# Completion tracking for the self-attention dense-weight slices in a fused perceiver layer (cross-attention, self-attention, mixture of experts)

A Trainium2 kernel in raw Bass, reviewed for correctness before it was run.

## The reference

~~~python
import numpy as np
import jax
import jax.numpy as jnp
def _softmax(x, axis=-1):
    return jax.nn.softmax(x, axis=axis)
def _gelu(x):
    return jax.nn.gelu(x, approximate=True)
def _silu(x):
    return jax.nn.silu(x)
def _sigmoid(x):
    return jax.nn.sigmoid(x)
def _layernorm(x, axis=-1, eps=1e-05):
    m = jnp.mean(x, axis=axis, keepdims=True)
    v = jnp.var(x, axis=axis, keepdims=True)
    return (x - m) / jnp.sqrt(v + eps)
def _scatter_add(tgt, idx, src, axis=0):
    return tgt.at[idx].add(src)
def _segment_sum(src, seg, n):
    return jax.ops.segment_sum(src, seg, n)
kernel_name = 'mk_perceiver_d1_seqx_r8_eabc8b'
def setup_inputs(seed: int=0):
    np.random.seed(seed)
    _w = jnp.asarray
    def _rec_inputs():
        import jax
        import jax.numpy as jnp
        _rk = jax.random.key(seed)
        x = -0.0003929 + 0.9999 * jax.random.normal(jax.random.fold_in(_rk, 1), (2, 128, 256), jnp.float32)
        _lenS = 128 - jax.random.randint(jax.random.fold_in(_rk, 7), (2,), 0, max(1, 128 // 4) + 1, jnp.int32)
        _lenS2 = 2048 - jax.random.randint(jax.random.fold_in(_rk, 8), (2,), 0, max(1, 2048 // 4) + 1, jnp.int32)
        _ctx_1024P = jax.random.normal(jax.random.fold_in(_rk, 11), (2, 16, 128), jnp.float32)
        _ctx_1024c = jax.random.dirichlet(jax.random.fold_in(_rk, 511), 0.3 * jnp.ones((16,), jnp.float32), (2, 2048))
        _ctx_1024t = jnp.einsum('bsk,bkd->bsd', _ctx_1024c, _ctx_1024P)
        _ctx_1024t = _ctx_1024t * jax.lax.rsqrt(jnp.mean(jnp.square(_ctx_1024t)) + 1e-12) * 0.953939
        ctx_1024 = -0.000494167 + 1.00018 * (_ctx_1024t + 0.3 * jax.random.normal(jax.random.fold_in(_rk, 611), (2, 2048, 128), jnp.float32))
        _validS = jnp.arange(128)[None, :] < _lenS[:, None]
        _validS2 = jnp.arange(2048)[None, :] < _lenS2[:, None]
        _causal = jnp.tril(jnp.ones((128, 128), dtype=bool))
        mask_BxS2_bf1 = jnp.ones((2, 2048), dtype=bool)
        return (x, ctx_1024, mask_BxS2_bf1)
    x, ctx_1024, mask_BxS2_bf1 = _rec_inputs()
    def _L0_xattn_setup():
        import jax, jax.numpy as jnp
        import numpy as np
        N_HEADS = 16
        N_KV_HEADS = 8
        HEAD_DIM = 128
        D_TEXT = 256
        D_VISION = 128
        GROUPS = N_HEADS // N_KV_HEADS
        key = jax.random.key(seed)
        ks = jax.random.split(key, 6)
        B, T_text, T_vis = (4, 256, 72)
        text_hidden = jax.random.normal(ks[0], (B, T_text, D_TEXT), dtype=jnp.float32)
        vision_tokens = jax.random.normal(ks[1], (B, T_vis, D_VISION), dtype=jnp.float32)
        vision_mask = jnp.ones((B, T_vis), dtype=bool)
        s = 0.02
        Wq = jax.random.normal(ks[2], (D_TEXT, N_HEADS * HEAD_DIM), dtype=jnp.float32) * s
        Wk = jax.random.normal(ks[3], (D_VISION, N_KV_HEADS * HEAD_DIM), dtype=jnp.float32) * s
        Wv = jax.random.normal(ks[4], (D_VISION, N_KV_HEADS * HEAD_DIM), dtype=jnp.float32) * s
        Wo = jax.random.normal(ks[5], (N_HEADS * HEAD_DIM, D_TEXT), dtype=jnp.float32) * s
        return {'text_hidden': text_hidden, 'vision_tokens': vision_tokens, 'vision_mask': vision_mask, 'Wq': Wq, 'Wk': Wk, 'Wv': Wv, 'Wo': Wo}
    _L0_xattn_all = _L0_xattn_setup()
    _L0_xattn_in = {k: v for k, v in _L0_xattn_all.items() if k in ('Wq', 'Wk', 'Wv', 'Wo')}
    del _L0_xattn_all
    def _L0_attn_setup():
        import jax, jax.numpy as jnp
        import numpy as np
        B, SQ, HIDDEN = (2, 256, 256)
        HEADS, GROUPS, KVC = (16, 4, 128)
        HPG = HEADS // GROUPS
        LAYER_INDEX = 1
        SCALE = KVC ** (-0.5)
        key = jax.random.key(seed)
        k1, k2, k3, k4 = jax.random.split(key, 4)
        return {'x': jax.random.normal(k1, (B, SQ, HIDDEN), jnp.float32), 'w_q': jax.random.normal(k2, (HIDDEN, HEADS * KVC), jnp.float32) * 0.02, 'w_kv': jax.random.normal(k3, (HIDDEN, 2 * GROUPS * KVC), jnp.float32) * 0.02, 'w_dense': jax.random.normal(k4, (HEADS * KVC, HIDDEN), jnp.float32) * 0.02}
    _L0_attn_all = _L0_attn_setup()
    _L0_attn_in = {k: v for k, v in _L0_attn_all.items() if k in ('w_q', 'w_kv', 'w_dense')}
    del _L0_attn_all
    def _L0_ffn_setup():
        import jax, jax.numpy as jnp
        import numpy as np
        B, S, H = (1, 128, 256)
        F = 128
        E = 16
        K = 2
        NS = 1
        ROUTE_SCALE = 1.0
        key = jax.random.key(seed)
        ks = jax.random.split(key, 8)
        def w(k, shape, fan_in):
            return jax.random.normal(k, shape, jnp.float32) * fan_in ** (-0.5)
        return {'hidden_states': jax.random.normal(ks[0], (B, S, H), jnp.float32), 'gate_w': w(ks[1], (H, E), H), 'expert_bias': jnp.zeros((E,), jnp.float32), 'shared_gate_w': w(ks[2], (H, F * NS), H), 'shared_up_w': w(ks[3], (H, F * NS), H), 'shared_down_w': w(ks[4], (F * NS, H), F * NS), 'experts_gate_up': w(ks[5], (E, H, 2 * F), H), 'experts_down': w(ks[6], (E, F, H), F)}
    _L0_ffn_all = _L0_ffn_setup()
    _L0_ffn_in = {k: v for k, v in _L0_ffn_all.items() if k in ('gate_w', 'expert_bias', 'shared_gate_w', 'shared_up_w', 'shared_down_w', 'experts_gate_up', 'experts_down')}
    del _L0_ffn_all
    return {'x': x, 'ctx_1024': ctx_1024, 'mask_BxS2_bf1': mask_BxS2_bf1, 'L0_xattn_Wq': _L0_xattn_in['Wq'], 'L0_xattn_Wk': _L0_xattn_in['Wk'], 'L0_xattn_Wv': _L0_xattn_in['Wv'], 'L0_xattn_Wo': _L0_xattn_in['Wo'], 'L0_attn_w_q': _L0_attn_in['w_q'], 'L0_attn_w_kv': _L0_attn_in['w_kv'], 'L0_attn_w_dense': _L0_attn_in['w_dense'], 'L0_ffn_gate_w': _L0_ffn_in['gate_w'], 'L0_ffn_expert_bias': _L0_ffn_in['expert_bias'], 'L0_ffn_shared_gate_w': _L0_ffn_in['shared_gate_w'], 'L0_ffn_shared_up_w': _L0_ffn_in['shared_up_w'], 'L0_ffn_shared_down_w': _L0_ffn_in['shared_down_w'], 'L0_ffn_experts_gate_up': _L0_ffn_in['experts_gate_up'], 'L0_ffn_experts_down': _L0_ffn_in['experts_down']}
def reference(x, ctx_1024, mask_BxS2_bf1, L0_xattn_Wq, L0_xattn_Wk, L0_xattn_Wv, L0_xattn_Wo, L0_attn_w_q, L0_attn_w_kv, L0_attn_w_dense, L0_ffn_gate_w, L0_ffn_expert_bias, L0_ffn_shared_gate_w, L0_ffn_shared_up_w, L0_ffn_shared_down_w, L0_ffn_experts_gate_up, L0_ffn_experts_down):
    import jax
    import jax.numpy as jnp
    def _L0_xattn_ref(text_hidden, vision_tokens, vision_mask, Wq, Wk, Wv, Wo):
        import jax, jax.numpy as jnp
        import numpy as np
        N_HEADS = 16
        N_KV_HEADS = 8
        HEAD_DIM = 128
        D_TEXT = 256
        D_VISION = 128
        GROUPS = N_HEADS // N_KV_HEADS
        B, T_text, _ = text_hidden.shape
        T_vis = vision_tokens.shape[1]
        scale = jnp.float32(np.sqrt(HEAD_DIM))
        q = (text_hidden @ Wq).reshape(B, T_text, N_HEADS, HEAD_DIM).transpose(0, 2, 1, 3)
        k = (vision_tokens @ Wk).reshape(B, T_vis, N_KV_HEADS, HEAD_DIM).transpose(0, 2, 1, 3)
        v = (vision_tokens @ Wv).reshape(B, T_vis, N_KV_HEADS, HEAD_DIM).transpose(0, 2, 1, 3)
        k = jnp.repeat(k, GROUPS, axis=1)
        v = jnp.repeat(v, GROUPS, axis=1)
        scores = jnp.einsum('bhtd,bhsd->bhts', q, k) / scale
        mask = vision_mask[:, None, None, :]
        scores = jnp.where(mask, scores, -jnp.inf)
        attn = jax.nn.softmax(scores, axis=-1)
        attn = jnp.nan_to_num(attn, nan=0.0)
        out = jnp.einsum('bhts,bhsd->bhtd', attn, v)
        out = out.transpose(0, 2, 1, 3).reshape(B, T_text, N_HEADS * HEAD_DIM)
        return out @ Wo
    def _L0_attn_ref(x, w_q, w_kv, w_dense):
        import jax, jax.numpy as jnp
        import numpy as np
        B, SQ, HIDDEN = (2, 256, 256)
        HEADS, GROUPS, KVC = (16, 4, 128)
        HPG = HEADS // GROUPS
        LAYER_INDEX = 1
        SCALE = KVC ** (-0.5)
        b, sq, _ = x.shape
        sk = sq
        q = jnp.einsum('bsh,he->bse', x, w_q).reshape(b, sq, GROUPS, HPG, KVC)
        kv = jnp.einsum('bsh,he->bse', x, w_kv)
        k, v = jnp.split(kv, 2, axis=-1)
        k = k.reshape(b, sk, GROUPS, KVC)
        v = v.reshape(b, sk, GROUPS, KVC)
        scores = jnp.einsum('bqgpd,bkgd->bgqpk', q, k) * (SCALE / LAYER_INDEX)
        scores = scores.astype(jnp.float32) * LAYER_INDEX
        causal = jnp.arange(sq)[:, None] >= jnp.arange(sk)[None, :]
        scores = jnp.where(causal[None, None, :, None, :], scores, -jnp.inf)
        probs = jax.nn.softmax(scores, axis=-1).astype(x.dtype)
        ctx = jnp.einsum('bgqpk,bkgd->bqgpd', probs, v).reshape(b, sq, HEADS * KVC)
        return jnp.einsum('bse,eh->bsh', ctx, w_dense)
    def _L0_ffn_ref(hidden_states, gate_w, expert_bias, shared_gate_w, shared_up_w, shared_down_w, experts_gate_up, experts_down):
        import jax, jax.numpy as jnp
        import numpy as np
        B, S, H = (1, 128, 256)
        F = 128
        E = 16
        K = 2
        NS = 1
        ROUTE_SCALE = 1.0
        b, s, h = hidden_states.shape
        x = hidden_states.reshape(-1, h)
        T = x.shape[0]
        router_logits = (x @ gate_w).astype(jnp.float32)
        scores = jax.nn.sigmoid(router_logits)
        _, selected = jax.lax.top_k(scores + expert_bias[None, :], K)
        top_scores = jnp.take_along_axis(scores, selected, axis=1)
        top_scores = top_scores / (top_scores.sum(-1, keepdims=True) + 1e-20)
        top_scores = top_scores * ROUTE_SCALE
        shared = jax.nn.silu(x @ shared_gate_w) * (x @ shared_up_w) @ shared_down_w
        comb = jnp.zeros((T, E), jnp.float32).at[jnp.arange(T)[:, None], selected].add(top_scores)
        routed = jnp.zeros_like(x)
        for e in range(E):
            gu = x @ experts_gate_up[e]
            g, u = jnp.split(gu, 2, axis=-1)
            routed = routed + comb[:, e:e + 1] * (jax.nn.silu(g) * u @ experts_down[e])
        return (shared + routed).reshape(b, s, h)
    x = x + _L0_xattn_ref(_layernorm(x, axis=-1), ctx_1024, mask_BxS2_bf1, L0_xattn_Wq, L0_xattn_Wk, L0_xattn_Wv, L0_xattn_Wo)
    x = x + _L0_attn_ref(_layernorm(x, axis=-1), L0_attn_w_q, L0_attn_w_kv, L0_attn_w_dense)
    x = x + _L0_ffn_ref(_layernorm(x, axis=-1), L0_ffn_gate_w, L0_ffn_expert_bias, L0_ffn_shared_gate_w, L0_ffn_shared_up_w, L0_ffn_shared_down_w, L0_ffn_experts_gate_up, L0_ffn_experts_down)
    return x
_drawn_inputs = setup_inputs
def setup_inputs(seed=0):
    import zlib
    import numpy as np
    out = dict(_drawn_inputs(seed))
    spreads = {'L0_ffn_expert_bias': (0.0, 0.1)}
    factors = {'L0_xattn_Wq': 3.14, 'L0_xattn_Wk': 3.142}
    for name, (base, spread) in spreads.items():
        noise = np.random.default_rng([zlib.crc32(name.encode()), seed]).standard_normal(out[name].shape)
        drawn = base * np.exp(spread * noise) if base else spread * noise
        out[name] = jnp.asarray(drawn.astype(out[name].dtype))
    for name, factor in factors.items():
        out[name] = (out[name] * factor).astype(out[name].dtype)
    return out
~~~

## The kernel before

This version failed with a semaphore race:

~~~text
SemaphoreRace: DVE (I-3545) waits for semaphore $170 ld_wd2 >= 48, which can be met by SP (I-357) (incremented it to 48) and also by SP (I-361) (incremented it to 64): on hardware the wait may pass after either.
~~~

Parts that the change does not touch are left out, as marked.

~~~python
from contextlib import ExitStack
import concourse.bass as bass
from concourse import mybir
ALU = mybir.AluOpType
ACT = mybir.ActivationFunctionType
AX = mybir.AxisListType
F32 = mybir.dt.float32
F32R = mybir.dt.float32r
U8 = mybir.dt.uint8
BF16 = mybir.dt.bfloat16
P = 128
NEG = -1e38
FAR = 3e38
EPS = 1e-5
def after(eng, sem, value):
    if not isinstance(value, int) or value > 0:
        eng.wait_ge(sem, value)
def later(g):
    return not isinstance(g, int) or g > 0
def perceiver_layer(nc, x, ctx_tokens, key_mask, xq_w, xk_w, xv_w, xo_w, sq_w, skv_w, sd_w,
                    gate_w, expert_bias, sh_gate_w, sh_up_w, sh_down_w, ex_gu_w, ex_down_w, out):
    B, T, H = x.shape
    _, KEYS, VIS = ctx_tokens.shape
    assert B == 2 and T == P and VIS == P and H == 2 * P
    HB = H // P
    XH = xq_w.shape[1] // P
    G = xk_w.shape[1] // P
    J = XH // G
    NBLK = KEYS // P
    CH = 512
    NCH = KEYS // CH
    SCALE = float(P) ** -0.5
    SH = sq_w.shape[1] // P
    R = skv_w.shape[1] // (2 * P)
    HR = SH // R
    E = gate_w.shape[1]
    F = ex_down_w.shape[1]
    RING = 4
    assert J == 2 and NCH == 4 and HR == 4 and F == P and E % RING == 0
    QD = 4
    LN = P // QD
    PAIR = 2 * CH
    BEATS = B * J * 2
    NB = G * BEATS
    SLOTS = 4
    LAST = B * G - 1
    assert BEATS == 8 and KEYS == 2 * PAIR and NBLK == 16
    NOKEY = -SCALE * NEG / 2
# ... lines 49 to 53 left out
    skv_v = skv_w.rearrange("(k p) (s r e) -> r s p k e", p=P, s=2, r=R)
    sd_v = sd_w.rearrange("(r h p) n -> r p h n", p=P, r=R)
    exgu_v = ex_gu_w.rearrange("e (k p) f -> e p k f", p=P)
    x_v = x.rearrange("b t d -> t b d")
    out_v = out.rearrange("b t d -> t b d")
    ctx_v = ctx_tokens.rearrange("b (p i) d -> b p (i d)", p=P)
    with ExitStack() as stack:
        def sb(name, shape, dt=F32):
            return stack.enter_context(nc.sbuf_tensor(name, shape, dt))
        def sem(name):
            return stack.enter_context(nc.semaphore(name))
# ... lines 65 to 112 left out
        blocks = [v.rearrange("p (q j k t) -> p q j k t", q=QD, j=J, k=NBLK) for v in (blocks0[:], ctx_raw[:])]
        wq2 = blocks0[:, 0:1024]
        wkv2 = blocks0[:, 1024:1536]
        wd2 = blocks0[:, 1536:2560]
        parts_hi = ctxT_hi[:].rearrange("p b k -> p (b k)")
        parts_lo = ctxT_lo[:].rearrange("p b k -> p (b k)")
# ... lines 119 to 133 left out
        work = probs[:].rearrange("p j k -> p (j k)")
        q2T = work[:, 0:1024].rearrange("p (h t) -> p h t", h=HR)
        k2T = work[:, 1024:1280]
        v2 = work[:, 1280:1536].rearrange("p (b d) -> p b d", b=B)
        p2 = work[:, 1536:2560].rearrange("p (b h k) -> p b h k", b=B, h=HR)
        p2T = work[:, 2560:3584].rearrange("p (b n) -> p b n", b=B)
        nm2 = work[:, 3584:3592].rearrange("p (b h) -> p b h", b=B)
        ds2 = work[:, 3600:3608].rearrange("p (b h) -> p b h", b=B)
        rd2 = work[:, 3616:3624].rearrange("p (b h) -> p b h", b=B)
        ring_gu = ctx_raw[:, 0:2048].rearrange("p (s k f) -> p s k f", s=RING, k=HB)
        ring_dn = ctx_raw[:, 2048:3072].rearrange("p (s n) -> p s n", s=RING)
        sg = ctx_raw[:, 3072:3584].rearrange("p (s t) -> p s t", s=2)
        hT = ctx_raw[:, 3584:4096].rearrange("p (s t) -> p s t", s=2)
        last_psum, last2_psum = sem("last_psum"), sem("last2_psum")
        pair = [stack.enter_context(nc.psum_tensor(f"pair{i}", [P, PAIR], F32)) for i in range(2)]
        rest_banks = [stack.enter_context(nc.psum_tensor(f"bank{i}", [P, CH], F32)) for i in range(4, 8)]
        bank = [pair[i // 2][:, i % 2 * CH:(i % 2 + 1) * CH] for i in range(4)] + [v[:] for v in rest_banks]
        X_BANK = bank[0:2]
        O_BANK = [bank[4][:, p * J * T:(p + 1) * J * T] for p in range(B)]
        O_FINAL = bank[3][:, 0:J * T]
        YO_BANK, WQK_BANK, Q_BANK = bank[5], bank[6], bank[7]
        D_LAST = (bank[7], bank[1])
        CTX_BANK = [bank[i] for i in (2, 3, 4, 5, 4, 5, 4, 5)]
        TURN_BANK = [bank[i] for i in (7, 6, 0, 1, 7, 6, 0, 1)]
        def hi_slot(c):
            return pT_hi[:, c].rearrange("p (x k) -> p x k", x=QD * J)
        def chunk(p, c):
            return pT[p].rearrange("p q j k t -> p (q j) (k t)")[:, :, c * P:(c + 1) * P]
        def hi_block(c, i):
            return pT_hi[:, c].rearrange("p (q j k t) -> p k j q t", q=QD, j=J, k=4)[:, i]
        def lo_block(p, blk):
            return pT[p].rearrange("p q j k t -> p k j q t")[:, blk]
        def turned_block(f, s):
            return (ctxT_hi, ctxT_lo)[s][:, f // 4, f % 4 * CH:(f % 4 + 1) * CH]
        GU, DWN, D_END = bank[0:2], (bank[3], bank[4], bank[5], bank[7]), (bank[2], bank[6])
        ld_x = sem("ld_x")
        ld_ctx = [sem(f"ld_ctx{i}") for i in range(B * NCH)]
        ld_mask = [sem(f"ld_mask{b}") for b in range(B)]
        ld_wq, ld_wk, ld_wv, ld_wo = sem("ld_wq"), sem("ld_wk"), sem("ld_wv"), sem("ld_wo")
        consts = sem("consts")
        mask_ready = sem("mask_ready")
        ln_stat, ln_pow, xn_ready = sem("ln_stat"), sem("ln_pow"), sem("xn_ready")
        xnT_psum, xnT_hi_ready, xnT_ready = sem("xnT_psum"), sem("xnT_hi_ready"), sem("xnT_ready")
        xnT_whole = sem("xnT_whole")
        wq_hi_ready, wq_ready = sem("wq_hi_ready"), sem("wq_ready")
        ctxT_psum, ctxT_hi_ready, ctxT_lo_ready = sem("ctxT_psum"), sem("ctxT_hi_ready"), sem("ctxT_lo_ready")
        ctx_hi_ready, ctx_lo_ready = sem("ctx_hi_ready"), sem("ctx_lo_ready")
        wv_hi_ready, wv_ready, wo_hi_ready, wo_ready = (
            sem("wv_hi_ready"), sem("wv_ready"), sem("wo_hi_ready"), sem("wo_ready"))
        wkT_psum, wkT_hi_ready, wkT_ready = sem("wkT_psum"), sem("wkT_hi_ready"), sem("wkT_ready")
        q_psum, q_hi_ready, q_ready = sem("q_psum"), sem("q_hi_ready"), sem("q_ready")
        qk_psum, qk_hi_ready, qk_lo_ready = sem("qk_psum"), sem("qk_hi_ready"), sem("qk_lo_ready")
        scores, masked, exps, turned = sem("scores"), sem("masked"), sem("exps"), sem("turned")
        landed = [sem(f"landed{b}") for b in range(B)]
        pT_hi_ready, pT_lo_ready = sem("pT_hi_ready"), sem("pT_lo_ready")
        final_psum, final_hi_ready, final_lo_ready = sem("final_psum"), sem("final_hi_ready"), sem("final_lo_ready")
        av, final_av = sem("av"), sem("final_av")
        rden_step, some_key_ready = sem("rden_step"), sem("some_key_ready")
        oT_hi_ready, oT_ready, y_psum, yT_hi_ready, yT_ready, out_psum, added = (
            sem("oT_hi_ready"), sem("oT_ready"), sem("y_psum"), sem("yT_hi_ready"), sem("yT_ready"),
            sem("out_psum"), sem("added"))
        ld_wq2, ld_wkv2, ld_wd2 = sem("ld_wq2"), sem("ld_wkv2"), sem("ld_wd2")
        wq2_hi_ready, wk2_hi_ready, wd2_hi_ready = sem("wq2_hi_ready"), sem("wk2_hi_ready"), sem("wd2_hi_ready")
        wq2_ready, wk2_ready, wd2_ready = sem("wq2_ready"), sem("wk2_ready"), sem("wd2_ready")
        wv2_ready = sem("wv2_ready")
        qa_psum, qb_psum, kv2_psum = sem("qa_psum"), sem("qb_psum"), sem("kv2_psum")
        first_q, first_kv, first_qk_ready, first_qb_ready = (
            sem("first_q"), sem("first_kv"), sem("first_qk_ready"), sem("first_qb_ready"))
        qa_ready, qb_ready, k2_ready, v2_ready = sem("qa_ready"), sem("qb_ready"), sem("k2_ready"), sem("v2_ready")
        s2_psum, s2_masked, s2_negmax, s2_exps, s2_rden, s2_probs = (
            sem("s2_psum"), sem("s2_masked"), sem("s2_negmax"), sem("s2_exps"), sem("s2_rden"), sem("s2_probs"))
        p2T_psum, p2T_ready, c2_psum, c2_hi_ready, c2_ready, d2_psum, added2 = (
            sem("p2T_psum"), sem("p2T_ready"), sem("c2_psum"), sem("c2_hi_ready"), sem("c2_ready"),
            sem("d2_psum"), sem("added2"))
        ld_gate = sem("ld_gate")
        ld_gu = [sem(f"ld_gu{i}") for i in range(RING)]
        ld_dn = [sem(f"ld_dn{i}") for i in range(RING)]
        gu_hi_ready, gu_ready = sem("gu_hi_ready"), sem("gu_ready")
        dn_hi_ready, dn_ready, h_hi_ready, h_lo_ready = (
            sem("dn_hi_ready"), sem("dn_ready"), sem("h_hi_ready"), sem("h_lo_ready"))
        logits, gate_exp, route_step = sem("logits"), sem("gate_exp"), sem("route_step")
        gu_psum, silu_ready, h_ready, down_psum, added3 = (
            sem("gu_psum"), sem("silu_ready"), sem("h_ready"), sem("down_psum"), sem("added3"))
        stored = sem("stored")
        def move(eng, p, a, q):
            eng.dma_start(pT[p][LN * q:LN * (q + 1), a].bitcast(F32),
                          blocks[p][LN * a:LN * (a + 1), q]).then_inc(landed[p], 16)
        block = stack.enter_context(nc.Block())
        @block.sync
        def _(sp):
            sp.dma_start(resid[:], x_v).then_inc(ld_x, 16)
            def load_wq(g):
                after(sp, wq_ready, g)
                sp.dma_start(wq[:], xq_v[g]).then_inc(ld_wq, 16)
            def load_wk(g):
                after(sp, wkT_psum, g)
                sp.dma_start(wk[:], xk_v[g]).then_inc(ld_wk, 16)
            def load_o(g):
                after(sp, wo_ready, g)
                sp.dma_start(wv[:], xv_v[g]).then_inc(ld_wv, 16)
                sp.dma_start(wo[:], xo_v[g]).then_inc(ld_wo, 16)
            def load_mask(p):
                b = 1 - p
                sp.dma_start(mask8[:, p, :], key_mask[b:b + 1, :].broadcast_to([P, KEYS])).then_inc(ld_mask[p], 16)
            def load_ctx(c):
                p, k = divmod(c, NCH)
                sp.dma_start(ctx_raw[:, c * CH:(c + 1) * CH],
                             ctx_v[1 - p, :, k * CH:(k + 1) * CH]).then_inc(ld_ctx[c], 16)
            load_wq(0)
            load_wk(0)
            load_mask(0)
            for c in range(1, B * NCH):
                load_ctx(c)
            load_mask(1)
            load_o(0)
            sp.dma_start(gatew[:], gate_w.rearrange("(k p) e -> p k e", p=P)).then_inc(ld_gate, 16)
            sp.dma_start(bias_b[:, 0, :], expert_bias.rearrange("(a e) -> a e", a=1).broadcast_to([P, E])
                         ).then_inc(ld_gate, 16)
            load_wq(1)
            load_wk(1)
            def move_blocks(g, p):
                after(sp, av, 4 * (2 * g + p - 1))
                sp.wait_ge(turned, 2 * (2 * g + p) + 2)
                for r in range(QD):
                    for q in range(QD):
                        move(sp, p, q, (q + r) % QD)
            load_wq(2)
            move_blocks(0, 0)
            load_wk(2)
            load_wq(3)
            with sp.Fori(1, G - 3) as g:
                move_blocks(g - 1, 1)
                load_wk(g + 2)
                move_blocks(g, 0)
                load_wq(g + 3)
                load_o(g)
            for g in range(G - 3, G):
                move_blocks(g - 1, 1)
                if g + 2 < G:
                    load_wk(g + 2)
                if g == G - 1:
                    load_o(g)
                move_blocks(g, 0)
                if g != G - 1:
                    load_o(g)
            sp.wait_ge(landed[0], 256 * G)
            def load_qkv(r):
                after(sp, wq2_ready, r)
                sp.dma_start(wq2.rearrange("p (k e) -> p k e", k=HB), sq_v[r]).then_inc(ld_wq2, 16)
                after(sp, wv2_ready, r)
                after(sp, wk2_ready, r)
                for i in range(2):
                    sp.dma_start(wkv2.rearrange("p (k s e) -> p k s e", k=HB, s=2)[:, :, i, :],
                                 skv_v[r, i]).then_inc(ld_wkv2, 16)
            def load_d(r):
                if isinstance(r, int) and r == R - 1:
                    sp.wait_ge(wq2_ready, R)
                    dst = wq2
                else:
                    after(sp, wd2_ready, r)
                    dst = wd2
                sp.dma_start(dst.rearrange("p (h n) -> p h n", h=HR), sd_v[r]).then_inc(ld_wd2, 16)
            load_qkv(0)
            load_d(0)
            sp.wait_ge(landed[1], 256 * (G - 1))
            sp.dma_start(ring_gu[:, 0, :, 0:F], sh_gate_w.rearrange("(k p) f -> p k f", p=P)).then_inc(ld_gu[0], 16)
            sp.dma_start(ring_gu[:, 0, :, F:2 * F], sh_up_w.rearrange("(k p) f -> p k f", p=P)).then_inc(ld_gu[0], 16)
            sp.dma_start(ring_dn[:, 0, :], sh_down_w).then_inc(ld_dn[0], 16)
            for m in range(1, RING):
                sp.dma_start(ring_gu[:, m], exgu_v[m - 1]).then_inc(ld_gu[m], 16)
                sp.dma_start(ring_dn[:, m, :], ex_down_w[m - 1]).then_inc(ld_dn[m], 16)
            load_qkv(1)
            with sp.Fori(1, R - 1) as r:
                load_qkv(r + 1)
                load_d(r)
            load_d(R - 1)
            def load_expert(i, s):
                m = RING * i + s
                sp.wait_ge(gu_ready, m - RING + 1)
                sp.dma_start(ring_gu[:, s], exgu_v[m - 1]).then_inc(ld_gu[s], 16)
                sp.wait_ge(dn_ready, m - RING + 1)
                sp.dma_start(ring_dn[:, s, :], ex_down_w[m - 1]).then_inc(ld_dn[s], 16)
            with sp.Fori(1, E // RING) as i:
                for s in range(RING):
                    load_expert(i, s)
            load_expert(E // RING, 0)
            for b in range(B):
                sp.wait_ge(added3, B * E + b + 1)
                sp.dma_start(out_v[:, b, :], resid[:, b, :]).then_inc(stored, 16)
            sp.wait_ge(stored, 16 * B)
        @block.gpsimd
        def _(pool):
            pool.memset(ident[:], 0.0).then_inc(consts, 1)
            pool.memset(causal[:], 0.0).then_inc(consts, 1)
            pool.memset(minus_half[:], -0.5).then_inc(consts, 1)
            pool.iota(rank[:, 0, :], [[-1, E]], base=E, channel_multiplier=0,
                      allow_small_or_imprecise_dtypes=True).then_inc(consts, 1)
            pool.wait_ge(consts, 4)
            pool.affine_select(out=ident[:], in_=ident[:], compare_op=ALU.not_equal, fill=1.0, base=0,
                               pattern=[[-1, P]], channel_multiplier=1).then_inc(consts, 1)
            pool.affine_select(out=causal[:], in_=causal[:], compare_op=ALU.is_ge, fill=NEG, base=0,
                               pattern=[[-1, P]], channel_multiplier=1).then_inc(consts, 1)
            pool.memset(ones[:], 1.0).then_inc(consts, 1)
            pool.wait_ge(consts, 7)
            def power(b, n):
                pool.wait_ge(ln_stat, 3 * (B * n + b + 1))
                pool.tensor_tensor(rstd[:, b], var_eps[:, b], minus_half[:], ALU.pow).then_inc(ln_pow, 1)
            def rest(dst, src, hi, ready):
                pool.tensor_tensor(dst, src, hi.bitcast(F32), ALU.subtract).then_inc(ready, 1)
            def rest_wq(g):
                pool.wait_ge(wq_hi_ready, g + 1)
                rest(wq_lo[:], wq[:], wq_hi[:], wq_ready)
            def rest_o(g):
                v, o = ((wkT_hi, wkT_lo), (wq_hi, wq_lo)) if isinstance(g, int) and g == G - 1 else (
                    (wv_hi, wv_lo), (wo_hi, wo_lo))
                pool.wait_ge(wv_hi_ready, g + 1)
                rest(v[1][:], wv[:], v[0][:], wv_ready)
                pool.wait_ge(wo_hi_ready, g + 1)
                rest(o[1][:], wo[:], o[0][:], wo_ready)
            def rest_p(u, p, c):
                pool.wait_ge(pT_hi_ready, 4 * u + c + 1)
                part = chunk(p, c)
                rest(part, part.bitcast(F32), hi_slot(c), pT_lo_ready)
            def beats(g, wq_on):
# ... lines 358 to 391 left out
            def split_q(r):
                pool.wait_ge(wq2_hi_ready, r + 1)
                rest(wq2_lo, wq2, wq2_hi, wq2_ready)
            def split_k(r):
                pool.wait_ge(wk2_hi_ready, r + 1)
                rest(wk2_lo, wk2, wk2_hi, wk2_ready)
            def split_d(r):
                pool.wait_ge(wd2_hi_ready, r + 1)
                if isinstance(r, int) and r == R - 1:
                    rest(wq2_lo, wq2, wq2_hi, wd2_ready)
                else:
                    rest(wd2_lo, wd2, wd2_hi, wd2_ready)
            def normalise(r):
                for b in range(B):
                    pool.wait_ge(s2_rden, 2 * r + b + 1)
                    pool.tensor_tensor(p2[:, b], p2[:, b], rd2[:, b].unsqueeze(2).broadcast_to([P, HR, P]),
                                       ALU.mult).then_inc(s2_probs, 1)
            split_q(0)
# ... lines 410 to 450 left out
        def _(pe):
            def product(dst, w, x, start, stop):
                pe.matmul(dst, w[1], x[0], start=start, stop=False)
                pe.matmul(dst, w[0], x[1], start=False, stop=False)
                return pe.matmul(dst, w[0], x[0], start=False, stop=stop)
            def ctx_chunk(c):
                p, k = divmod(c, NCH)
# ... lines 458 to 463 left out
                last.then_inc(ctxT_psum, 1)
            def xn_transpose(b, n, dst):
                pe.wait_ge(xn_ready, B * n + b + 1)
                for k in range(HB):
                    last = pe.transpose(dst[:, k * P:(k + 1) * P], xn[:, b, k * P:(k + 1) * P], ident[:])
                last.then_inc(xnT_psum, 1)
            def wk_transpose(g):
# ... lines 471 to 488 left out
            def score(g, m):
# ... lines 490 to 494 left out
                for i in range(2):
                    keys = slice((2 * h + i) * CH, (2 * h + i + 1) * CH)
                    dst = bank[2 * (m % 2) + i]
                    last = product(dst, (qk_hi[:, p, j], qk_lo[:, p, j]), (ctxT_hi[:, p, keys], ctxT_lo[:, p, keys]),
                                   True, True)
                last.then_inc(scores, 1)
            def attend(u, p, c):
                pe.wait_ge(pT_lo_ready, 4 * u + c + 1)
                dst = O_BANK[p].rearrange("p (j q t) -> p j q t", j=J, q=QD)
                for i in range(4):
                    blk = 4 * c + i
                    last = product(dst, (ctx_hi[:, p, blk], ctx_lo[:, p, blk]),
                                   (hi_block(c, i), lo_block(p, blk)), blk == 0, blk == NBLK - 1)
                last.then_inc(av, 1)
# ... lines 509 to 595 left out
            def attend_final(c):
                pe.wait_ge(final_lo_ready, 4 + c + 1)
                dst = O_FINAL.rearrange("p (j t) -> p j t", j=J)
                for i in range(4):
                    blk = 4 * c + i
                    last = product(dst, (ctx_hi[:, 1, blk], ctx_lo[:, 1, blk]),
                                   (ctxT_hi[:, :, blk * P:(blk + 1) * P], ctxT_lo[:, :, blk * P:(blk + 1) * P]),
                                   blk == 0, blk == NBLK - 1)
# ... lines 604 to 612 left out
            QA, QB, KV, D_BANK = bank[0], bank[1], bank[2], bank[7]
            SC, PC = bank[3:5], bank[5:7]
            XT = [(xnT_hi[:, k, :], xnT_lo[:, k, :]) for k in range(HB)]
            def keep_warm(where, count):
                for _ in range(count):
                    pe.matmul(where, pT_hi[:, 0, 0:P], pT_hi[:, 0, 0:CH], start=True, stop=True)
            def query(head, cols, done):
                dst, h = (QA, QB)[head // 2], head % 2
                for k in range(HB):
                    at = (k * HR + head) * P
                    last = product(dst[:, h * B * T + cols.start:h * B * T + cols.stop],
                                   (wq2_hi[:, at:at + P], wq2_lo[:, at:at + P]),
                                   [v[:, cols] for v in XT[k]], k == 0, k == HB - 1)
                if h == 1:
                    last.then_inc(done, 1)
            def queries2(r, cols):
                pe.wait_ge(wq2_ready, r + 1)
                for head in range(HR):
                    query(head, cols, (qa_psum, qb_psum)[head // 2])
            def keys_values2(r, cols, done):
                pe.wait_ge(wk2_ready, r + 1)
                pe.wait_ge(wv2_ready, r + 1)
# ... lines 635 to 640 left out
                for b in range(cols.start // T, cols.stop // T):
                    for k in range(HB):
                        last = pe.matmul(KV[:, (B + b) * P:(B + b + 1) * P], xnT[:, k, b * T:(b + 1) * T],
                                         wv2[:, k], start=(k == 0), stop=(k == HB - 1))
                last.then_inc(done, 1)
            def scores2(r, b):
                for h in range(HR):
                    mm = pe.matmul(SC[b][:, h * P:(h + 1) * P], q2T[:, h, b * T:(b + 1) * T],
                                   k2T[:, b * T:(b + 1) * T], start=True, stop=True)
# ... lines 650 to 655 left out
            def dense2(r):
                pe.wait_ge(wd2_ready, r + 1)
                for b in range(B):
                    pe.wait_ge(c2_ready, 2 * r + b + 1)
                    for h in range(HR):
                        cols = slice(h * P, (h + 1) * P)
                        mm = product(D_BANK[:, b * H:(b + 1) * H], (c2_hi[:, b, cols], c2_lo[:, b, cols]),
                                     (wd2_hi[:, h * H:(h + 1) * H], wd2_lo[:, h * H:(h + 1) * H]),
                                     h == 0, h == HR - 1)
                mm.then_inc(d2_psum, 1)
            def dense_end(r, b):
                hi, lo = (wq2_hi, wq2_lo) if r == R - 1 else (wd2_hi, wd2_lo)
                pe.wait_ge(wd2_ready, r + 1)
                pe.wait_ge(c2_ready, 2 * r + b + 1)
                for h in range(HR):
                    cols = slice(h * P, (h + 1) * P)
                    mm = product(D_LAST[b][:, b * H:(b + 1) * H], (c2_hi[:, b, cols], c2_lo[:, b, cols]),
                                 (hi[:, h * H:(h + 1) * H], lo[:, h * H:(h + 1) * H]),
                                 r == R - 2 and h == 0, r == R - 1 and h == HR - 1)
                if r == R - 1:
                    mm.then_inc(last2_psum, 1)
            def turn2(r, b):
                pe.wait_ge(s2_probs, 2 * r + b + 1)
                for h in range(HR):
                    mm = pe.transpose(PC[b][:, h * P:(h + 1) * P], p2[:, b, h], ident[:])
                mm.then_inc(p2T_psum, 1)
# ... lines 682 to 801 left out
        def _(act):
# ... lines 803 to 856 left out
            def p_round(g, p, c):
# ... lines 858 to 861 left out
                act.activation(hi_slot(c), chunk(p, c).bitcast(F32), ACT.Copy).then_inc(pT_hi_ready, 1)
            def oT_copy(n, src, p, done, count):
                if isinstance(n, int):
                    act.wait_ge(some_key_ready, p + 1)
                act.wait_ge(done, count)
                act.activation(oT_hi[:], src, ACT.Copy, scale=some_key[:, p]).then_inc(oT_hi_ready, 1)
            def yT_copy(n):
# ... lines 869 to 932 left out
            with act.Fori(2, G - 2) as g:
                group(g, True, True, True)
            group(G - 2, False, True, True)
            group(G - 1, False, False, True, last=True)
            o_round(G - 1)
            final_hi(0)
            final_hi(1)
            exp_row(G - 1, 3)
            for f in range(2, 8):
                final_hi(f)
            p_round(G - 1, 0, 0)
            oT_unit(LAST - 2, 1)
            p_round(G - 1, 0, 1)
            yT_copy(LAST - 2)
            p_round(G - 1, 0, 2)
            p_round(G - 1, 0, 3)
            oT_copy(LAST - 1, O_FINAL, 1, final_av, 4)
            act.wait_ge(ld_wq2, 16)
            act.activation(wq2_hi, wq2, ACT.Copy).then_inc(wq2_hi_ready, 1)
            act.wait_ge(ld_wkv2, 32)
            act.activation(wk2_hi, wk2, ACT.Copy).then_inc(wk2_hi_ready, 1)
            act.activation(wv2, wv2_raw, ACT.Copy).then_inc(wv2_ready, 1)
            yT_copy(LAST - 1)
            act.wait_ge(ld_wd2, 16)
            act.activation(wd2_hi, wd2, ACT.Copy).then_inc(wd2_hi_ready, 1)
            QA, KV, PC = bank[0], bank[2], bank[5:7]
            def q_half(cols):
                return QA[:].rearrange("p (h t) -> p h t", h=2)[:, :, cols]
            def copy_q(r):
                after(act, s2_psum, 2 * r)
                act.wait_ge(qa_psum, r + 1)
                act.activation(q2T[:, 0:2].rearrange("p h t -> p (h t)"), QA[:], ACT.Copy).then_inc(qa_ready, 1)
            def copy_k(r):
                act.wait_ge(kv2_psum, r + 1)
                act.activation(k2T, KV[:, 0:B * T], ACT.Copy).then_inc(k2_ready, 1)
            def exps2(r, b):
                act.wait_ge(s2_negmax, 2 * r + b + 1)
                for h in range(HR):
                    act.activation(p2[:, b, h], p2[:, b, h], ACT.Exp, bias=nm2[:, b, h:h + 1],
                                   accum_out=ds2[:, b, h:h + 1]).then_inc(s2_exps, 1)
            def copy_c(r):
                for b in range(B):
                    act.wait_ge(c2_psum, 2 * r + b + 1)
                    act.activation(c2_hi[:, b], PC[b][:], ACT.Copy).then_inc(c2_hi_ready, 1)
            def group2(r, before, behind):
                if before:
                    exps2(r, 0)
                if before:
                    copy_c(r - 1)
                exps2(r, 1)
                if behind:
                    copy_q(r + 1)
                if r == 1:
                    for s in range(RING):
                        act.wait_ge(ld_gu[s], 32 if s == 0 else 16)
                        act.activation(gu_hi[:, s], ring_gu[:, s].rearrange("p k f -> p (k f)"),
                                       ACT.Copy).then_inc(gu_hi_ready, 1)
                if r == R - 2:
                    for s in range(RING):
                        act.wait_ge(ld_dn[s], 16)
                        act.activation(dn_hi[:, s], ring_dn[:, s], ACT.Copy).then_inc(dn_hi_ready, 1)
                    act.wait_ge(qb_psum, R)
                    act.wait_ge(ld_wd2, 16 * R)
                    act.activation(wq2_hi, wq2, ACT.Copy).then_inc(wd2_hi_ready, 1)
                if behind:
                    copy_k(r + 1)
                for b in range(B):
                    act.wait_ge(p2T_psum, 2 * r + b + 1)
                    act.activation(p2T[:, b], PC[b][:], ACT.Copy).then_inc(p2T_ready, 1)
            oT_unit(LAST - 1, 0)
            xnT_rows = xnT_copy(0, 1, WQK_BANK)
            yT_copy(LAST)
            xnT_copy_whole(0, 1, xnT_rows)
            act.wait_ge(first_q, 1)
            act.activation(q2T[:, 0:2, 0:T], q_half(slice(0, T)), ACT.Copy).then_inc(first_qk_ready, 1)
            act.wait_ge(first_kv, 1)
            act.activation(k2T[:, 0:T], KV[:, 0:T], ACT.Copy).then_inc(first_qk_ready, 1)
            xnT_rows = xnT_copy(1, 1, WQK_BANK)
            xnT_copy_whole(1, 1, xnT_rows)
            exps2(0, 0)
            act.wait_ge(qa_psum, 1)
            act.activation(q2T[:, 0:2, T:2 * T], q_half(slice(T, 2 * T)), ACT.Copy).then_inc(qa_ready, 1)
            act.wait_ge(kv2_psum, 1)
            act.activation(k2T[:, T:2 * T], KV[:, T:2 * T], ACT.Copy).then_inc(k2_ready, 1)
            group2(0, False, True)
            for r in range(1, R - 1):
                group2(r, True, True)
            group2(R - 1, True, False)
            copy_c(R - 1)
            def silu(m, s):
                after(act, h_ready, m - 1)
                act.wait_ge(gu_psum, m + 1)
                act.activation(sg[:, s % 2], GU[s % 2][:, 0:B * T], ACT.Silu).then_inc(silu_ready, 1)
            rows = [xnT_copy(b, 2, (bank[2], bank[5])[b]) for b in range(B)]
            for b in range(B):
                xnT_copy_whole(b, 2, rows[b])
            act.wait_ge(logits, 1)
            act.activation(sc.rearrange("p b e -> p (b e)"), bank[6][:, 0:B * E], ACT.Exp,
                           scale=-1.0).then_inc(gate_exp, 1)
            def round_gu(m, s, fill):
                act.wait_ge(gu_psum, m - RING + 1)
                act.wait_ge(ld_gu[s], fill)
                act.activation(gu_hi[:, s], ring_gu[:, s].rearrange("p k f -> p (k f)"),
                               ACT.Copy).then_inc(gu_hi_ready, 1)
            def round_dn(m, s, fill):
                act.wait_ge(down_psum, m - RING + 1)
                act.wait_ge(ld_dn[s], fill)
                act.activation(dn_hi[:, s], ring_dn[:, s], ACT.Copy).then_inc(dn_hi_ready, 1)
            def unit(i, s, gu_on, dn_on):
                m = RING * i + s
                silu(m, s)
                if gu_on:
                    t, turn = (s + 3) % RING, i + (s + 3) // RING
                    round_gu(m + 3, t, 16 * turn + (32 if t == 0 else 16))
                act.wait_ge(h_ready, m + 1)
                act.activation(hT_hi[:, s], hT[:, s % 2], ACT.Copy).then_inc(h_hi_ready, 1)
                if dn_on:
                    t, turn = (s + 1) % RING, i + (s + 1) // RING
                    round_dn(m + 1, t, 16 * (turn + 1))
            for s in range(RING):
                unit(0, s, s >= 1, s == RING - 1)
            with act.Fori(1, E // RING - 1) as i:
                for s in range(RING):
                    unit(i, s, True, True)
            for s in range(RING):
# ... lines 1058 to 1060 left out
        def _(dve):
# ... lines 1062 to 1104 left out
            def mask_pair(g, m):
                def count(v):
                    return v if isinstance(v, int) else dve.to_reg(v)
                M = BEATS * g + m
# ... lines 1109 to 1180 left out
            QB, KV, D_BANK = bank[1], bank[2], bank[7]
            SC, PC = bank[3:5], bank[5:7]
            def first_qb(b, done, count, ready):
                cols = slice(b * T, (b + 1) * T)
                dve.wait_ge(done, count)
                dve.tensor_copy(q2T[:, 2:4, cols],
                                QB[:].rearrange("p (h t) -> p h t", h=2)[:, :, cols]).then_inc(ready, 1)
            def scale2(r, b):
                dve.wait_ge(s2_psum, 2 * r + b + 1)
                dve.scalar_tensor_tensor(p2[:, b], SC[b][:].rearrange("p (h k) -> p h k", h=HR), SCALE,
                                         causal[:].unsqueeze(1).broadcast_to([P, HR, P]),
                                         ALU.mult, ALU.add).then_inc(s2_masked, 1)
            def max2(r, b):
# ... lines 1194 to 1197 left out
            def round_q(r):
                after(dve, qb_psum, r)
                dve.wait_ge(ld_wq2, 16 * (r + 1))
                round_to(wq2_hi, wq2, wq2_hi_ready)
            def round_kv(r):
                after(dve, kv2_psum, r)
# ... lines 1204 to 1206 left out
            def round_d(r):
                after(dve, d2_psum, r)
                dve.wait_ge(ld_wd2, 16 * (r + 1))
                round_to(wd2_hi, wd2, wd2_hi_ready)
            dve.wait_ge(ld_x, 16)
            norm_stats(0, 0)
# ... lines 1213 to 1302 left out
            def group2(r, before, behind, split):
# ... lines 1304 to 1309 left out
                for b in range(B):
                    dve.wait_ge(s2_exps, HR * (2 * r + b + 1))
                    dve.reciprocal(rd2[:, b], ds2[:, b]).then_inc(s2_rden, 1)
                if split:
# ... lines 1314 to 1423 left out
_INS = ['x', 'ctx_1024', 'mask_BxS2_bf1', 'L0_xattn_Wq', 'L0_xattn_Wk', 'L0_xattn_Wv', 'L0_xattn_Wo',
# ... lines 1425 to 1427 left out
_OUTS = [((2, 128, 256), 'float32')]
def kernel(**inputs):
# ... lines 1430 to 1435 left out
    for name in _INS:
        a = _np.ascontiguousarray(inputs[name])
        arrays[f"in_{name}_dram"] = a
        args.append(nc.dram_tensor(f"in_{name}_dram", a.shape, _mybir.dt.from_np(a.dtype), kind="ExternalInput").ap())
    for i, (shape, dtype) in enumerate(_OUTS):
        dt = _mybir.dt.from_np(_np.dtype(dtype))
        args.append(nc.dram_tensor(f"out_{i}_dram", shape, dt, kind="ExternalOutput").ap())
# ... lines 1443 to 1447 left out
~~~

## The change

The self-attention output projection streams its weight in R = 4 slices. The first three go through `wd2`, and the last goes into the query-weight buffer `wq2` once the query weights have been split. Because the last load may be in flight together with the third, it now counts on its own semaphore, `ld_wd2_last`. The scalar engine, which rounds that last slice into `wq2_hi`, waits for 16 on it. The vector engine's waits on `ld_wd2` then depend only on the three `wd2` loads.

~~~diff
--- before.py
+++ after.py
@@ -192,8 +192,9 @@
         oT_hi_ready, oT_ready, y_psum, yT_hi_ready, yT_ready, out_psum, added = (
             sem("oT_hi_ready"), sem("oT_ready"), sem("y_psum"), sem("yT_hi_ready"), sem("yT_ready"),
             sem("out_psum"), sem("added"))
         ld_wq2, ld_wkv2, ld_wd2 = sem("ld_wq2"), sem("ld_wkv2"), sem("ld_wd2")
+        ld_wd2_last = sem("ld_wd2_last")
         wq2_hi_ready, wk2_hi_ready, wd2_hi_ready = sem("wq2_hi_ready"), sem("wk2_hi_ready"), sem("wd2_hi_ready")
         wq2_ready, wk2_ready, wd2_ready = sem("wq2_ready"), sem("wk2_ready"), sem("wd2_ready")
         wv2_ready = sem("wv2_ready")
         qa_psum, qb_psum, kv2_psum = sem("qa_psum"), sem("qb_psum"), sem("kv2_psum")
@@ -287,13 +288,13 @@
                                  skv_v[r, i]).then_inc(ld_wkv2, 16)
             def load_d(r):
                 if isinstance(r, int) and r == R - 1:
                     sp.wait_ge(wq2_ready, R)
-                    dst = wq2
+                    dst, done = wq2, ld_wd2_last
                 else:
                     after(sp, wd2_ready, r)
-                    dst = wd2
-                sp.dma_start(dst.rearrange("p (h n) -> p h n", h=HR), sd_v[r]).then_inc(ld_wd2, 16)
+                    dst, done = wd2, ld_wd2
+                sp.dma_start(dst.rearrange("p (h n) -> p h n", h=HR), sd_v[r]).then_inc(done, 16)
             load_qkv(0)
             load_d(0)
             sp.wait_ge(landed[1], 256 * (G - 1))
             sp.dma_start(ring_gu[:, 0, :, 0:F], sh_gate_w.rearrange("(k p) f -> p k f", p=P)).then_inc(ld_gu[0], 16)
@@ -991,9 +992,9 @@
                     for s in range(RING):
                         act.wait_ge(ld_dn[s], 16)
                         act.activation(dn_hi[:, s], ring_dn[:, s], ACT.Copy).then_inc(dn_hi_ready, 1)
                     act.wait_ge(qb_psum, R)
-                    act.wait_ge(ld_wd2, 16 * R)
+                    act.wait_ge(ld_wd2_last, 16)
                     act.activation(wq2_hi, wq2, ACT.Copy).then_inc(wd2_hi_ready, 1)
                 if behind:
                     copy_k(r + 1)
                 for b in range(B):
~~~

## The check

The check is the build for the chip, then a run in the instruction-level simulator with its race detector on. The run must end, and the outputs must be finite and agree with the reference within bounds. The ways it can end:

A. it passes
B. a data race: two accesses to the same memory (SBUF, PSUM or DRAM) that nothing orders, a PSUM bank conflict among them
C. a semaphore race: a wait that different increments can meet, or an increment or clear that is not ordered with a wait and can change what the wait sees
D. deadlock or hang: instructions wait on each other for ever, whether the build finds the cycle, the simulator stops, or the run times out
E. NaN or inf turns up in an output or on the way
F. wrong values: finite, but they differ from the reference by more than the check allows
G. a read of memory that was never written or still holds another tile's data, or an access out of bounds
H. the build refuses the kernel: no space, an operand or instruction that the hardware rules do not allow, or a check of the builder such as low-precision accumulation
I. the chip stops the program with an error

## The review, before the run

Sizes: `skv_w` has 2·4·128 columns, so R = 4. `load_d` runs for r = 0, for r = 1 and 2 in the `Fori`, and for r = 3.

**`ld_wd2`.** It now receives 16, 32 and 48. The waits are ACT `act.wait_ge(ld_wd2, 16)` and DVE `16 * (r + 1)`, that is 32 and 48. Loads 1 and 2 sit behind `after(sp, wd2_ready, r)`, so each is issued only after the previous slice was rounded and its rest taken. At most one load is outstanding on this semaphore, so the reported race is closed. The old fault was the one the Trainium skill describes under "DMA: Bandwidth & Descriptors": two DMAs in flight on one semaphore can fill each other's count.

**`ld_wd2_last`.** One increment of 16 and one wait of 16, with no loop. No wait for 64 on `ld_wd2` remains in the code shown. Safe.

**`wq2` buffer.** Load 3 waits for `wq2_ready >= 4`, which follows DVE's rounding and Pool's rest of query slice 3. Both readers of the old contents are finished. Safe.

**`wq2_hi`, `wq2_lo`.** ACT overwrites `wq2_hi` after `act.wait_ge(qb_psum, R)`, so PE has finished the queries of r = 3. Pool overwrites `wq2_lo` after `wd2_hi_ready >= 4`, which needs all four increments. Safe.

**`wd2_ready`.** Only Pool increments it, in order; the PE waits of r + 1 are sound if Pool's own waits are.

**`wd2_hi_ready`: least trusted.** Four roundings increment it: ACT for r = 0, DVE `round_d(1)`, DVE `round_d(2)`, and ACT for r = 3. Pool's `split_d(r)` waits for r + 1.

The first three are chained through `wd2_ready` and the loads. The question is whether DVE's third increment is ordered before ACT's.
- ACT's last rounding needs `s2_negmax >= 6`, `c2_psum >= 4`, `qa_psum` and `qb_psum` at 4, `ld_dn`, and `ld_wd2_last`. None names `round_d(2)`.
- Through SP: load 3's own wait is only `wq2_ready >= 4`. The earlier race report shows that DVE's wait for 48 was not ordered before load 3. So `round_d(2)` does not precede `round_q(3)` on DVE, and Pool takes `split_q(3)` without waiting for `split_d(2)`.
- Through DVE: `round_d(2)` waits for `d2_psum >= 2`, the end of `dense2(1)`. That needs `copy_c(1)`, which ACT runs inside its own `group2(2)`. The maximum of (2, 1) very probably stands earlier on DVE, so `s2_negmax` gives no order.
- Through PE: `queries2(3)` has no visible wait on the `wd2` slice of r = 2. `dense_end` takes that wait later.

So ACT can raise `wd2_hi_ready` from 2 to 3 before DVE does. Pool's `split_d(2)` would then pass and compute `wd2 - wd2_hi` on an unfinished `wd2_hi`. The wait for 3 can be met by DVE or by ACT, the same pattern as before one stage downstream. The old wait for 64 did not order this either; the new one requires even less. The earlier report would come first in time, because ACT's last increment follows load 3.

What could close it is omitted code: a DVE order with `round_d(2)` before the second maximum, or a PE wait ahead of `queries2(3)`. The first would delay the softmax, and ACT's order (`copy_q` before the `p2T` copies) suggests that the queries run early.

**Other counts.** `ld_wq2` and `ld_wkv2` have their reuse guarded by `wq2_ready`, `wk2_ready` and `wv2_ready`. `ld_gu[0]` takes 32 for its first pair and then 16 per turn, matching `16 * turn + 32`. `gu_hi_ready` and `dn_hi_ready` are incremented only by ACT in the code shown.

**Deadlock.** The new wait depends on SP, which depends on Pool's `split_q(3)`; ACT already needed the same load. No new cycle.

**Build and numerics.** One more semaphore: `ld_wd2` is $170, and about 55 were declared after it, so the 256 limit should hold. Shapes, dtypes and arithmetic are unchanged.

Chances: A 27%, B 8%, C 57%, D 2%, E 1%, F 3%, G 1%, H 1%, I 0%.

Forecast: C.

## The result

The version failed with a semaphore race.

~~~text
SemaphoreRace: Pool (I-651) waits for semaphore $174 wd2_hi_ready >= 3, which can be met by Activation (I-2823) (incremented it to 3) and also by DVE (I-3545) (incremented it to 4): on hardware the wait may pass after either.
~~~

## The repair

A later version passed the same check. Against the failing version:

~~~diff
--- before.py
+++ after.py
@@ -187,19 +187,19 @@
         landed = [sem(f"landed{b}") for b in range(B)]
         pT_hi_ready, pT_lo_ready = sem("pT_hi_ready"), sem("pT_lo_ready")
         final_psum, final_hi_ready, final_lo_ready = sem("final_psum"), sem("final_hi_ready"), sem("final_lo_ready")
         av, final_av = sem("av"), sem("final_av")
         rden_step, some_key_ready = sem("rden_step"), sem("some_key_ready")
         oT_hi_ready, oT_ready, y_psum, yT_hi_ready, yT_ready, out_psum, added = (
             sem("oT_hi_ready"), sem("oT_ready"), sem("y_psum"), sem("yT_hi_ready"), sem("yT_ready"),
             sem("out_psum"), sem("added"))
         ld_wq2, ld_wkv2, ld_wd2 = sem("ld_wq2"), sem("ld_wkv2"), sem("ld_wd2")
-        ld_wd2_last = sem("ld_wd2_last")
+        ld_wd2_last, wd2_last_hi_ready = sem("ld_wd2_last"), sem("wd2_last_hi_ready")
         wq2_hi_ready, wk2_hi_ready, wd2_hi_ready = sem("wq2_hi_ready"), sem("wk2_hi_ready"), sem("wd2_hi_ready")
         wq2_ready, wk2_ready, wd2_ready = sem("wq2_ready"), sem("wk2_ready"), sem("wd2_ready")
         wv2_ready = sem("wv2_ready")
         qa_psum, qb_psum, kv2_psum = sem("qa_psum"), sem("qb_psum"), sem("kv2_psum")
         first_q, first_kv, first_qk_ready, first_qb_ready = (
             sem("first_q"), sem("first_kv"), sem("first_qk_ready"), sem("first_qb_ready"))
         qa_ready, qb_ready, k2_ready, v2_ready = sem("qa_ready"), sem("qb_ready"), sem("k2_ready"), sem("v2_ready")
         s2_psum, s2_masked, s2_negmax, s2_exps, s2_rden, s2_probs = (
             sem("s2_psum"), sem("s2_masked"), sem("s2_negmax"), sem("s2_exps"), sem("s2_rden"), sem("s2_probs"))
@@ -391,22 +391,23 @@
             for c in range(4):
                 rest_p(LAST - 1, 0, c)
             def split_q(r):
                 pool.wait_ge(wq2_hi_ready, r + 1)
                 rest(wq2_lo, wq2, wq2_hi, wq2_ready)
             def split_k(r):
                 pool.wait_ge(wk2_hi_ready, r + 1)
                 rest(wk2_lo, wk2, wk2_hi, wk2_ready)
             def split_d(r):
-                pool.wait_ge(wd2_hi_ready, r + 1)
                 if isinstance(r, int) and r == R - 1:
+                    pool.wait_ge(wd2_last_hi_ready, 1)
                     rest(wq2_lo, wq2, wq2_hi, wd2_ready)
                 else:
+                    pool.wait_ge(wd2_hi_ready, r + 1)
                     rest(wd2_lo, wd2, wd2_hi, wd2_ready)
             def normalise(r):
                 for b in range(B):
                     pool.wait_ge(s2_rden, 2 * r + b + 1)
                     pool.tensor_tensor(p2[:, b], p2[:, b], rd2[:, b].unsqueeze(2).broadcast_to([P, HR, P]),
                                        ALU.mult).then_inc(s2_probs, 1)
             split_q(0)
             split_k(0)
             power(0, 1)
@@ -988,19 +989,19 @@
                         act.wait_ge(ld_gu[s], 32 if s == 0 else 16)
                         act.activation(gu_hi[:, s], ring_gu[:, s].rearrange("p k f -> p (k f)"),
                                        ACT.Copy).then_inc(gu_hi_ready, 1)
                 if r == R - 2:
                     for s in range(RING):
                         act.wait_ge(ld_dn[s], 16)
                         act.activation(dn_hi[:, s], ring_dn[:, s], ACT.Copy).then_inc(dn_hi_ready, 1)
                     act.wait_ge(qb_psum, R)
                     act.wait_ge(ld_wd2_last, 16)
-                    act.activation(wq2_hi, wq2, ACT.Copy).then_inc(wd2_hi_ready, 1)
+                    act.activation(wq2_hi, wq2, ACT.Copy).then_inc(wd2_last_hi_ready, 1)
                 if behind:
                     copy_k(r + 1)
                 for b in range(B):
                     act.wait_ge(p2T_psum, 2 * r + b + 1)
                     act.activation(p2T[:, b], PC[b][:], ACT.Copy).then_inc(p2T_ready, 1)
             oT_unit(LAST - 1, 0)
             xnT_rows = xnT_copy(0, 1, WQK_BANK)
             yT_copy(LAST)
             xnT_copy_whole(0, 1, xnT_rows)
~~~

## Which parts matter

Each of these was run through the same check:

- only the part of the repair at lines 196 to 196 (from `ld_wd2_last = sem("ld_wd2_last")`) of the failing version: failed with a semaphore race, as before
- the repair without its part at lines 400 to 404 (from `pool.wait_ge(wd2_hi_ready, r + 1)`) of the failing version: deadlocked ("DeadlockException: Deadlock detected! / simulate(): machine quiescent with 32 timeline(s) still parked — deadlock: /   core 0 I-2026: parked on DeviceAcquire { device: Engine { engine: PE, component: WAIT_STAGE }, role: OTHER, parts: DeviceParts { mask: 65535, mode: 0 } }")
- the repair without its part at lines 997 to 997 (from `act.activation(wq2_hi, wq2, ACT.Copy).then_inc(wd2_hi_ready, 1)`) of the failing version: failed with a semaphore race, as before

## Why

Four roundings increment `wd2_hi_ready` in the failing version. ACT does slice 0 with `act.activation(wd2_hi, wd2, ACT.Copy).then_inc(wd2_hi_ready, 1)`. DVE does slices 1 and 2 in `round_d`. ACT does slice 3 with `act.activation(wq2_hi, wq2, ACT.Copy).then_inc(wd2_hi_ready, 1)`. Pool reads the count in `split_d` with `pool.wait_ge(wd2_hi_ready, r + 1)`.

The increments for slices 0, 1 and 2 are chained. Load 1 waits for `wd2_ready >= 1` and load 2 for `wd2_ready >= 2`. Each of these needs Pool's split of the slice before, so ACT's first increment gives 1 and DVE's `round_d(1)` gives 2.

Slice 3 is outside that chain. Its load goes to `wq2`, is issued after load 2 in SP's program, and has one wait of its own, `sp.wait_ge(wq2_ready, R)`. ACT then waits for `qb_psum`, for `ld_wd2_last` and for what stands earlier in its program. Nothing there depends on `round_d(2)`. After the value 2, DVE's slice 2 and ACT's slice 3 may therefore increment in either order.

The message shows this pair. The threshold 3 is r + 1 for r = 2, so Pool I-651 is `split_d(2)`. Activation raised the count to 3. That is its second increment, since its first gave 1. DVE I-3545 raised it to 4. The previous report names the same DVE number waiting for `ld_wd2 >= 48`, which is 16·(2 + 1), the wait of `round_d(2)`. In the simulated order, slice 3 thus supplied the count that `split_d(2)` takes to mean that `wd2_hi` holds slice 2.

The repair gives ACT's last rounding its own semaphore, `wd2_last_hi_ready`. `split_d(R - 1)` waits for 1 on it, and the other splits keep `wd2_hi_ready`. That semaphore now counts 1, 2, 3 from the chained roundings, so 3 can only mean slice 2. This is a cure: Pool now waits for the producer of the buffer it reads.

The runs of parts show that the wait and the increment must change together.
- With the declaration alone, the semaphore race stays, because nothing uses the new semaphore.
- Without lines 400 to 404, the kernel deadlocks. In code order, Pool's `split_d(3)` waits for `wd2_hi_ready >= 4`, and ACT's last rounding, which supplied the fourth increment, now raises the other semaphore. The count stops at 3, `wd2_ready` stops short of 4, and PE's `turn2` for r = 3 waits for Pool's `normalise(3)`, which stands behind that split. The tool names a parked PE instruction, which agrees with this but does not by itself identify it.
- Without line 997, the race stays, since ACT still increments `wd2_hi_ready`. By count, `split_d(3)` would also wait for ever for `wd2_last_hi_ready`; that run reported only the race.

No line of the repair is unrelated. The `ld_wd2_last` change cured a separate race on the loads and stays in the passing version. By the code, the race on `wd2_hi_ready` was already in the version before: its wait for 64 on `ld_wd2` did not order DVE's rounding either. No run shows that version getting past its first report.

The evidence does not settle where `round_d(2)` stands in DVE's program, since those lines are left out, nor what values a run allowed to continue would have given.

## On a chip

It can do harm. By the code, Pool may compute `wd2 - wd2_hi` before DVE has rounded slice 2, and then raise `wd2_ready`, so PE may multiply with a `wd2_hi` and `wd2_lo` that do not belong together and give finite wrong sums. This rests on the code and on the Trainium skill's "Trainium Architecture — The Big Picture", which says that engines run in parallel and synchronise only through semaphores; how often the bad order occurs on a chip is not shown.

## The review in hindsight

The review was right in letter and in place. The deciding step was to list every engine that increments `wd2_hi_ready` and then search ACT's last rounding for a wait that implies DVE's third increment: "None names `round_d(2)`." From there it derived the order that the tool reported: "ACT can raise `wd2_hi_ready` from 2 to 3 before DVE does."

It also used the earlier report as evidence. If DVE's wait for 48 was not ordered before load 3, then `round_d(2)` cannot come before `round_q(3)` on DVE, since load 3 needs `wq2_ready >= 4`. That closed the path through SP without the omitted lines.

The step through DVE, that the maximum of (2, 1) "very probably stands earlier", was a guess about lines left out. It was marked as one, and the shown code could not settle it.

## What to carry to other kernels

When a report says that two increments can meet one wait, follow the same two items through every later semaphore in the pipeline. Here, splitting the load semaphore left the rounding semaphore counting the same two slices, from two engines whose increments nothing ordered.

For each counting semaphore, list the engines that increment it and, for each wait that should count one increment and not another, find what keeps the other from meeting it. When an item moves to its own semaphore, change the increment and the matching wait together: in the runs above, changing only one of them left the race or deadlocked.
